# A change to a kernel

A Trainium2 kernel in raw Bass. Each change is traced through the code before it is run; then its result is given, and at the end why.

## The inputs

From the reference program:

~~~python
kernel_name = 'mk_dlrm_tower_d1_rec_r8_75a49c'
~~~

The reference program's inputs, by name, type and shape:

~~~text
dense_ctx: float32 [1024, 16]
ids: int32 [1024, 26]
tbl_0: float32 [12500, 32]
tbl_1: float32 [1250, 32]
tbl_2: float32 [1250, 32]
tbl_3: float32 [125000, 32]
tbl_4: float32 [1000, 32]
tbl_5: float32 [125000, 32]
tbl_6: float32 [125000, 32]
tbl_7: float32 [1000, 32]
tbl_8: float32 [12500, 32]
tbl_9: float32 [1000, 32]
tbl_10: float32 [1000, 32]
tbl_11: float32 [125000, 32]
tbl_12: float32 [12500, 32]
tbl_13: float32 [12500, 32]
tbl_14: float32 [1000, 32]
tbl_15: float32 [125000, 32]
tbl_16: float32 [125000, 32]
tbl_17: float32 [1000, 32]
tbl_18: float32 [1000, 32]
tbl_19: float32 [1250, 32]
tbl_20: float32 [125000, 32]
tbl_21: float32 [1000, 32]
tbl_22: float32 [12500, 32]
tbl_23: float32 [1000, 32]
tbl_24: float32 [12500, 32]
tbl_25: float32 [1000, 32]
W_top1: float32 [272, 512]
b_top1: float32 [512]
W_top2: float32 [512, 256]
b_top2: float32 [256]
W_top3: float32 [256, 1]
L0_rec_W1: float32 [128, 26, 26]
L0_rec_b1: float32 [128]
L0_rec_W2: float32 [128, 128, 26]
L0_rec_b2: float32 [128]
~~~

## The kernel

This version passes the check below. Lines that stand in the diff are not repeated here, as marked.

~~~python
from contextlib import ExitStack
import concourse.bass as bass
from concourse import mybir
F32 = mybir.dt.float32
# ... lines 5 to 11 stand in the diff
    H = w1.shape[0]
# ... lines 13 to 56 stand in the diff
        bias1 = sb("bias1", [P, C1])
# ... lines 58 to 92 stand in the diff
        slot_free = sem("slot_free")
        emb_ready = sem("emb_ready")
# ... lines 95 to 134 stand in the diff
            with nc.allow_non_contiguous_dma(reason="small vectors onto the partitions"):
# ... lines 136 to 153 stand in the diff
            pool.wait_ge(ident0, 1)
            nc.gpsimd.affine_select(out=ident[:], in_=ident[:], pattern=[[-1, P]], compare_op=ALU.not_equal,
                                    fill=1.0, base=0, channel_multiplier=1).then_inc(ident_ready, 1)
            pool.wait_ge(ids_in, 16)
            with pool.Fori(0, B // P // 2) as pair:
                for slot in range(2):
                    pool.wait_ge(slot_free, pair * 2 + slot + 1)
                    nc.gpsimd.tensor_copy(ids_now[:, slot, :], ids_all[:, bass.ds(pair * 2 + slot, 1), :]).then_inc(ids_copied, 1)
                    pool.wait_ge(ids_copied, pair * 2 + slot + 1)
                    pool.sem_inc(ids_passed, 1)
                    for f in range(NF):
                        nc.gpsimd.indirect_dma_start(
                            out=rows_e[:, slot, f * K:(f + 1) * K], out_offset=None, in_=tables[f],
                            in_offset=bass.IndirectOffsetOnAxis(ap=ids_now[:, slot, f:f + 1], axis=0),
# ... lines 168 to 249 stand in the diff
            def ring_bank():
                n = fill[0]
                fill[0] += 1
                if n >= 4:
                    pe.wait_ge(ring_drained, n - 3)
                return ring[n % 4]
            pe.wait_ge(ident_ready, 1)
            pe.wait_ge(w2_in, 16)
# ... lines 258 to 349 stand in the diff
                act.wait_ge(ring_full, n + 1)
                nc.scalar.activation(dst, ring[n % 4][0:rows, 0:cols], ACT.Copy).then_inc(ring_drained, 1)
            n = 0
            for c in range(n_w2t):
                w = min(4, NF - 4 * c) * H
# ... lines 355 to 404 stand in the diff
def kernel(**inputs):
    import numpy as _np
    import concourse.bacc as _bacc
    from concourse import mybir as _mybir
    from concourse.bass_utils import run_bass_kernel_spmd as _run
    nc = _bacc.Bacc("TRN2", target_bir_lowering=False, num_devices=1)
    arrays, aps = {}, {}
    for name in _INS:
        a = _np.ascontiguousarray(inputs[name])
# ... lines 414 to 421 stand in the diff
~~~

## The check

Each version is built for the chip and then run in the instruction-level simulator with its race detector on. The run must end, and the outputs must be finite and agree with the reference within bounds. A version can fail by a data race, a semaphore race, a deadlock, NaN or inf, wrong values, a read of memory that it has not written, or a refusal by the build. The simulator fills memory that was never written with NaN and refuses most reads of bytes that still belong to an earlier tile. The race detector takes semaphore waits and drains, with what follows from them, as order. Queue order serves between TensorE's matmuls and transposes, except in the row-tile case below; on another engine it does not order a compute instruction's write after an earlier compute instruction's read, whatever the distance. It also counts as data races, when nothing orders them, two engines on one PSUM bank and 32-partition quadrant, reads included; two matmuls from different row tiles of one tiling mode into one bank and quadrant; and two Pool instructions in which different Q7 cores both read or both write the same 16 partitions, the cores being counted from each operand's start partition. A wait on an engine's compute instruction covers its earlier compute instructions. Most reads of SBUF or PSUM bytes last written under another tensor's name are refused, padding included.

## Change 1, to the kernel above

~~~diff
--- before.py
+++ after.py
@@ -5,7 +5,7 @@
 I32 = mybir.dt.int32
 ALU = mybir.AluOpType
 ACT = mybir.ActivationFunctionType
-def build_tower(nc, dense, ids, tables, w_top1, b_top1, w_top2, b_top2, w_top3, w1, b1, w2, b2, out):
+def build_tower(nc, dense, ids, tables, w_top1, b_top1, w_top2, b_top2, w_top3, w1, b1, w2, b2, out, gram_rows):
     B, DC = dense.shape
     NF = len(tables)
     K = tables[0].shape[1]
@@ -13,44 +13,71 @@
     N1, N2 = w_top1.shape[1], w_top2.shape[1]
     P = 128
     Q = P // K
-    GF = NF // 2
-    ND = (GF + 1) // 2
-    NP = GF * ND
-    R = NP + 1 + GF
+    NA, NU, NT = 11, 6, 9
+    NB = NU + NT
+    U0, T0 = NA, NA + NU
+    def n_pairs(n):
+        return n * (n + 1) // 2
+    PA, PB, PT = n_pairs(NA), n_pairs(NB), n_pairs(NT)
+    ONE_ROW = PA
+    T_ROW = PA + 1
+    CUBIC_ROWS = T_ROW + PT
+    ROWS = (PB, CUBIC_ROWS + NA)
+    L0, L1 = 1 + NA + NU, NF
+    COLS = L0 + L1
+    WRAP_A, WRAP_T = NA // 2, NT // 2
+    SLOT_B = NA + WRAP_A
+    SLOT_T = SLOT_B + NB + NU
+    SLOTS = SLOT_B + 2 * NB + WRAP_T
+    SLOT_L = WRAP_A
+    l_order = [(WRAP_A + i) % NA for i in range(NA)] + list(range(NA, NF))
+    C_BB = 0
+    C_AA = C_BB + PB
+    C_B1 = C_AA + PA
+    C_TT = C_B1 + 1
+    C_AB = C_TT + PT
+    C_TU = C_AB + NA * NB
+    C_UU = C_TU + NT * NU
+    RW = C_UU + NU * NU
     UB = 16
+    UNITS = 4
     BT = P // Q
-    HB = 512
-    HALVES, TILES = B // HB, HB // P
+    HB = 256
+    BLOCKS = B // HB - 1
     QUAD = 4
-    RW = 2 * NP + 1 + GF * GF
-    AB = 2 * NP + 1
-    FX = GF + ND - 1
-    GROWS = NF + GF
-    GRAMS = GROWS * GF
-    NG = -(-GRAMS // P)
-    GC = -(-GRAMS // NG)
-    G_LAST = GRAMS - (NG - 1) * GC
+    GRAMS = NA * NF
+    GC = 96
+    NG = -(-GRAMS // GC)
     C1, C2 = N1 // P, N2 // P
-    FILLS_T = TILES * (BT // QUAD) * 2
-    FILLS_H = FILLS_T + C1
-    assert K == 32 and NG == 4 and GF % 2 == 1 and NF == 2 * GF and H == P and FILLS_H % 4 == 0
+    FILLS_T = BT // QUAD * 2
+    VOFF = [(0, l_order[i]) for i in range(NA + NU)] + [(1, f) for f in l_order]
+    NV = len(VOFF)
+    assert K == 32 and NF == NA + NB and NA % 2 and NB % 2 and NT % 2 and H == P
+    assert RW <= 512 and COLS == NV + 1 and NG == 3 and PB >= CUBIC_ROWS and C_AA + PB <= RW
     with ExitStack() as ctx:
         def sb(name, shape, dt=F32):
             return ctx.enter_context(nc.sbuf_tensor(name, shape, dt))
         def sem(name):
             return ctx.enter_context(nc.semaphore(name))
-        moments = sb("moments", [P, 2 * NF * HB])
-        cubic_w = sb("cubic_w", [NP + 1, 2 * NF, H])
-        pairs = sb("pairs", [P, 2, UB, 2, R])
-        block_e = sb("block_e", [P, 2, UB, Q, NF])
+        big = sb("big", [P, NF * RW])
+        moments = big[:, 0:COLS * HB]
+        cin_w = big[:, :]
+        cubic_w = sb("cubic_w", [P, NV, H])
+        pairs = sb("pairs", [P, UNITS, UB, sum(ROWS)])
+        block_e = sb("block_e", [P, UNITS, UB, Q, 1 + NF])
         rows_e = sb("rows_e", [P, 2, NF * K])
-        emb_t = sb("emb_t", [P, 2 * FX, BT])
-        gram = sb("gram", [P, NG, HB])
-        gram_w = sb("gram_w", [P, NG, H])
+        emb_t = sb("emb_t", [P, SLOTS, BT])
+        gram = sb("gram", [GC, NG, HB])
+        gram_w = sb("gram_w", [PB, NG + 1, H])
         wt1 = sb("wt1", [P, 3, N1])
         wt2 = sb("wt2", [P, C1, N2])
         wt3 = sb("wt3", [P, C2])
-        dense_t = sb("dense_t", [DC, B])
+        dense_y = sb("dense_y", [P, B])
+        dense_t = dense_y[0:DC, :]
+        y_all = dense_y[32:33, :]
+        z_sb = sb("z_sb", [P, 2, HB])
+        h1_sb = sb("h1_sb", [P, C1, HB])
+        h2_sb = sb("h2_sb", [P, C2, HB])
         ids_all = sb("ids_all", [P, B // P, NF], I32)
         ids_now = sb("ids_now", [P, 2, NF], I32)
         ident = sb("ident", [P, P])
@@ -58,35 +85,32 @@
         bias2 = sb("bias2", [P, C2])
         bias_in = sb("bias_in", [P, 2])
         bias_z = sb("bias_z", [P, 2])
-        y_row = gram[0:1, 0, :]
         ring = [ctx.enter_context(nc.psum_tensor(f"ring{i}", [P, 512], F32)) for i in range(4)]
         z_bank = [ctx.enter_context(nc.psum_tensor(f"z_bank{i}", [P, 512], F32)) for i in range(2)]
         h2_bank = [ctx.enter_context(nc.psum_tensor(f"h2_bank{i}", [P, 512], F32)) for i in range(2)]
-        class Region:
-            def __init__(self):
-                self.at = 0
-            def take(self, n):
-                self.at += n
-                return moments[:, self.at - n:self.at]
-        pre = Region()
-        w1_raw = pre.take(NF * NF)
-        w2_raw = pre.take(H * NF)
-        w2_t = pre.take(NF * H)
-        w1_sym = pre.take(RW)
-        gram_w_rows = pre.take(GROWS * GF)
-        cin_w = pre.take(NF * RW)
-        dense_rows = pre.take(B // P * DC).rearrange("p (t c) -> p t c", c=DC)
-        mlp = Region()
-        z_sb = mlp.take(2 * HB)
-        h1_sb = mlp.take(C1 * HB)
-        h2_sb = mlp.take(C2 * HB)
+        late_units = pairs[:, 2:4].rearrange("p u b r -> p (u b r)")
+        taken = [0]
+        def take(n):
+            taken[0] += n
+            return late_units[:, taken[0] - n:taken[0]]
+        w1_raw = take(NF * NF)
+        w2_t = take(NF * H)
+        w1_sym = take(RW)
+        gram_w_rows = take(GRAMS)
+        dense_rows = take(B // P * DC).rearrange("p (t c) -> p t c", c=DC)
+        w2_raw = cubic_w[:].rearrange("p v h -> p (v h)")[:, 0:H * NF]
+        pairs_flat = [pairs[:, u].rearrange("p b r -> p (b r)") for u in range(UNITS)]
+        block_flat = [block_e[:, u].rearrange("p b q f -> p (b q f)") for u in range(UNITS)]
+        RS = sum(ROWS)
+        QS = 1 + NF
+        emb = emb_t[:].rearrange("p s b -> p (s b)")
         def view(base, off, *dims):
             return bass.AP(base.tensor, base.offset + off, [list(base.ap[0])] + [list(d) for d in dims])
         ids_in = sem("ids_in")
         w1_in, w2_in, b_in, dense_in = sem("w1_in"), sem("w2_in"), sem("b_in"), sem("dense_in")
         mlp_w_in = sem("mlp_w_in")
         gathered = [sem("gathered0"), sem("gathered1")]
-        gram_in = sem("gram_in")
+        gram_out, gram_in = sem("gram_out"), sem("gram_in")
         y_out = sem("y_out")
         ident0, ident_ready, ids_copied = sem("ident0"), sem("ident_ready"), sem("ids_copied")
         ids_passed = sem("ids_passed")
@@ -95,40 +119,44 @@
         unit_ready = sem("unit_ready")
         w1_sym_ready, gram_rows_ready = sem("w1_sym_ready"), sem("gram_rows_ready")
         sym_step, cin_w_ready, bias_ready = sem("sym_step"), sem("cin_w_ready"), sem("bias_ready")
-        zeroed = sem("zeroed")
-        unit_free = sem("unit_free")
+        begun = sem("begun")
         ring_full = sem("ring_full")
         z_full, h2_full, y_full = sem("z_full"), sem("h2_full"), sem("y_full")
         ring_drained = sem("ring_drained")
         z_ready, h2_ready, y_ready = sem("z_ready"), sem("h2_ready"), sem("y_ready")
         n_w2t = -(-NF // 4)
-        n_dense = B // HB
-        n_gw = 1
-        n_v = 2 * NF // 4
-        first_w2t = 0
-        first_gw = first_w2t + n_w2t
-        first_dense = first_gw + n_gw
+        n_dense = B // 512
+        n_v = -(-NV // 4)
+        first_gw = n_w2t
+        first_dense = first_gw + 1
         first_cin = first_dense + n_dense
         first_v = first_cin + NF
         first_main = first_v + n_v
-        def rotations(d):
-            if d == 0:
-                return [(0, GF, 0)]
-            return [(0, GF - d, 0), (GF - d, d, GF)]
-        def gram_runs(lo, hi):
-            cut = (lo // GC + 1) * GC
-            return [(lo, hi)] if hi <= cut else [(lo, cut), (cut, hi)]
-        UNIT_OPS = 3 + Q
-        GRAM_DMAS = sum(len(gram_runs(r * GF, r * GF + GF)) for r in range(GROWS))
+        FILLS_B = 2 * FILLS_T + C1
+        assert FILLS_B % 4 == 0 and (FILLS_T + C1) % 4 == 0
+        CONSTS = 2 * UNITS + UNITS * Q
+        UNIT_OPS = 4 + Q
+        def full_block(i):
+            return dict(fills=i * FILLS_B, units=i * 4, blocks=i, tile=i * 2, tiles=2)
+        def tile_block(i):
+            return dict(fills=BLOCKS * FILLS_B + i * (FILLS_T + C1), units=BLOCKS * 4 + i * 2, blocks=BLOCKS + i,
+                        tile=BLOCKS * 2 + i, tiles=1)
+        def dense_at(at, w):
+            return slice(at, at + w) if isinstance(at, int) else bass.ds(at, w)
+        N_SYM = sum(1 + 2 * (n // 2) for n in (NA, NB, NT)) + 4
+        N_FIRST = sum(1 + 2 * (n // 2) for n in (NA, NB)) + NT + NB - 1
+        N_SECOND = sum(2 * (n // 2) for n in (NA, NB)) + NT - 1
+        def rotations(n, d):
+            return [(0, n, 0)] if d == 0 else [(0, n - d, 0), (n - d, d, n)]
         block = ctx.enter_context(nc.Block())
         @block.sync
         def _(sp):
             sp.dma_start(ids_all[:], ids.rearrange("(t p) f -> p t f", p=P)).then_inc(ids_in, 16)
             sp.dma_start(w2_raw, w2.rearrange("h i l -> h (i l)")).then_inc(w2_in, 16)
             sp.dma_start(w1_raw, w1.rearrange("h i j -> h (i j)")).then_inc(w1_in, 16)
-            sp.dma_start(dense_rows, dense.rearrange("(t p) c -> p t c", p=P)).then_inc(dense_in, 16)
             sp.dma_start(bias_in[:, 0:1], b1.rearrange("(h a) -> h a", a=1)).then_inc(b_in, 16)
             sp.dma_start(bias_in[:, 1:2], b2.rearrange("(h a) -> h a", a=1)).then_inc(b_in, 16)
+            sp.dma_start(dense_rows, dense.rearrange("(t p) c -> p t c", p=P)).then_inc(dense_in, 16)
             sp.dma_start(wt1[:, 0:2, :], w_top1[0:2 * P, :].rearrange("(c p) n -> p c n", p=P)).then_inc(mlp_w_in, 16)
             sp.dma_start(wt1[0:DC, 2, :], w_top1[2 * P:2 * P + DC, :]).then_inc(mlp_w_in, 16)
             sp.dma_start(wt2[:], w_top2.rearrange("(c p) n -> p c n", p=P)).then_inc(mlp_w_in, 16)
@@ -136,18 +164,23 @@
                 sp.dma_start(wt3[:], w_top3.rearrange("(c p) a -> p (c a)", p=P)).then_inc(mlp_w_in, 16)
                 sp.dma_start(bias1[:], b_top1.rearrange("(c p) -> p c", p=P)).then_inc(mlp_w_in, 16)
                 sp.dma_start(bias2[:], b_top2.rearrange("(c p) -> p c", p=P)).then_inc(mlp_w_in, 16)
-            with sp.Fori(0, HALVES) as half:
-                row0 = sp.snap(half * HB)
-                sp.wait_ge(ring_drained, half * FILLS_H + first_main + FILLS_T)
-                for r in range(GROWS):
-                    group, field = (0, r) if r < NF else (1, r - GF)
-                    src = moments[NP + 1:R, (group * NF + field) * HB:(group * NF + field + 1) * HB]
-                    for lo, hi in gram_runs(r * GF, r * GF + GF):
-                        dst = gram[lo % GC:lo % GC + hi - lo, lo // GC, :]
-                        sp.dma_start(dst, src[lo - r * GF:hi - r * GF, :]).then_inc(gram_in, 16)
-                sp.wait_ge(y_ready, half + 1)
-                sp.dma_start(out.rearrange("b a -> a b")[:, bass.ds(row0, HB)], y_row).then_inc(y_out, 16)
-            sp.wait_ge(y_out, 16 * HALVES)
+            def stack_gram(k):
+                w = k["tiles"] * P
+                sp.wait_ge(ring_drained, k["fills"] + first_main + k["tiles"] * FILLS_T)
+                src = view(moments[CUBIC_ROWS:ROWS[1]], L0 * HB, [HB, NF], [1, w])
+                sp.dma_start(gram_rows[:, :, 0:w], src).then_inc(gram_out, 16)
+                sp.wait_ge(gram_out, k["blocks"] * 16 + 16)
+                rows = gram_rows.rearrange("i l b -> (i l) b")
+                for c in range(NG):
+                    n = min(GC, GRAMS - c * GC)
+                    sp.dma_start(gram[0:n, c, 0:w], rows[c * GC:c * GC + n, 0:w]).then_inc(gram_in, 16)
+            with sp.Fori(0, BLOCKS) as i:
+                stack_gram(full_block(i))
+            for i in range(2):
+                stack_gram(tile_block(i))
+            sp.wait_ge(y_ready, BLOCKS + 2)
+            sp.dma_start(out.rearrange("b a -> a b"), y_all).then_inc(y_out, 16)
+            sp.wait_ge(y_out, 16)
         @block.gpsimd
         def _(pool):
             nc.gpsimd.memset(ident[:], 0.0).then_inc(ident0, 1)
@@ -168,82 +201,105 @@
                         ).then_inc(gathered[slot], 16)
         @block.vector
         def _(dve):
-            for u in range(2):
-                nc.vector.memset(block_e[:, u], 0.0).then_inc(zeroed, 1)
-                nc.vector.memset(pairs[:, u, :, :, NP:NP + 1], 1.0).then_inc(slot_free, 1)
+            def add(dst, a, b, signal):
+                nc.vector.tensor_tensor(dst, a, b, ALU.add).then_inc(signal, 1)
+            def copy(dst, src, signal):
+                nc.vector.tensor_copy(dst, src).then_inc(signal, 1)
+            def constants(u):
+                nc.vector.memset(block_e[:, u], 0.0).then_inc(unit_ready, 1)
+                nc.vector.memset(pairs[:, u, :, PB + ONE_ROW:PB + ONE_ROW + 1], 1.0).then_inc(unit_ready, 1)
+            def diagonal_ones(u):
+                for q in range(Q):
+                    nc.vector.memset(block_e[q * K:(q + 1) * K, u, :, q, 0:1], 1.0).then_inc(unit_ready, 1)
             dve.wait_ge(w1_in, 16)
             dve.wait_ge(b_in, 32)
-            nc.vector.tensor_copy(view(w1_sym, NP, [1, 1]), bias_in[:, 0:1]).then_inc(w1_sym_ready, 1)
-            nc.vector.tensor_tensor(view(w1_sym, AB, [GF, GF], [1, GF]), view(w1_raw, GF, [NF, GF], [1, GF]),
-                                    view(w1_raw, GF * NF, [1, GF], [NF, GF]), ALU.add).then_inc(w1_sym_ready, 1)
-            for g in range(2):
-                at, f0 = (0, 0) if g == 0 else (NP + 1, GF)
-                nc.vector.tensor_copy(view(w1_sym, at, [1, GF]),
-                                      view(w1_raw, f0 * (NF + 1), [NF + 1, GF])).then_inc(w1_sym_ready, 1)
-                for d in range(1, ND):
-                    for i, n, back in rotations(d):
-                        a, b = f0 + i, f0 + i + d - back
-                        nc.vector.tensor_tensor(view(w1_sym, at + d * GF + i, [1, n]),
-                                                view(w1_raw, a * NF + b, [NF + 1, n]),
-                                                view(w1_raw, b * NF + a, [NF + 1, n]), ALU.add).then_inc(w1_sym_ready, 1)
-            nc.vector.tensor_copy(view(gram_w_rows, 0, [GF, GF], [1, GF]),
-                                  view(w1_raw, 0, [1, GF], [NF, GF])).then_inc(gram_rows_ready, 1)
-            nc.vector.tensor_tensor(view(gram_w_rows, GF * GF, [GF, GF], [1, GF]), view(w1_raw, GF, [1, GF], [NF, GF]),
-                                    view(w1_raw, GF * NF, [NF, GF], [1, GF]), ALU.add).then_inc(gram_rows_ready, 1)
-            nc.vector.tensor_copy(view(gram_w_rows, NF * GF, [GF, GF], [1, GF]),
-                                  view(w1_raw, GF * NF + GF, [1, GF], [NF, GF])).then_inc(gram_rows_ready, 1)
+            for at, n, f0 in ((C_BB, NB, U0), (C_AA, NA, 0), (C_TT, NT, T0)):
+                copy(view(w1_sym, at, [1, n]), view(w1_raw, f0 * (NF + 1), [NF + 1, n]), w1_sym_ready)
+                for d in range(1, n // 2 + 1):
+                    for i, m, wrap in rotations(n, d):
+                        a, b = f0 + i, f0 + i + d - wrap
+                        add(view(w1_sym, at + d * n + i, [1, m]), view(w1_raw, a * NF + b, [NF + 1, m]),
+                            view(w1_raw, b * NF + a, [NF + 1, m]), w1_sym_ready)
+            copy(view(w1_sym, C_B1, [1, 1]), bias_in[:, 0:1], w1_sym_ready)
+            add(view(w1_sym, C_AB, [NB, NA], [1, NB]), view(w1_raw, U0, [NF, NA], [1, NB]),
+                view(w1_raw, U0 * NF, [1, NA], [NF, NB]), w1_sym_ready)
+            add(view(w1_sym, C_TU, [NU, NT], [1, NU]), view(w1_raw, T0 * NF + U0, [NF, NT], [1, NU]),
+                view(w1_raw, U0 * NF + T0, [1, NT], [NF, NU]), w1_sym_ready)
+            copy(view(w1_sym, C_UU, [NU, NU], [1, NU]), view(w1_raw, U0 * NF + U0, [NF, NU], [1, NU]), w1_sym_ready)
+            first = NA - WRAP_A
+            copy(view(gram_w_rows, 0, [NF, NA], [1, first]), view(w1_raw, WRAP_A, [NF, NA], [1, first]), gram_rows_ready)
+            copy(view(gram_w_rows, first, [NF, NA], [1, WRAP_A]), view(w1_raw, 0, [NF, NA], [1, WRAP_A]), gram_rows_ready)
+            add(view(gram_w_rows, NA, [NF, NA], [1, NB]), view(w1_raw, U0, [NF, NA], [1, NB]),
+                view(w1_raw, U0 * NF, [1, NA], [NF, NB]), gram_rows_ready)
             nc.vector.tensor_scalar(bias_z[:], bias_in[:], float(K), None, ALU.mult).then_inc(bias_ready, 1)
+            for u in range(2):
+                constants(u)
             dve.wait_ge(ring_drained, first_cin + NF)
-            steps = 0
-            for term in range(2):
-                for g in range(2):
-                    l0, at, f0 = (GF, 0, 0) if g == 0 else (0, NP + 1, GF)
-                    xs, ls = (GF, 1) if g == 0 else (1, GF)
-                    for d in range(ND):
-                        if term == 1 and d == 0:
-                            continue
-                        for i, n, back in rotations(d):
-                            j = i + d - back
-                            last, kept = (j, i) if term == 0 else (i, j)
-                            dst = view(cin_w, l0 * RW + at + d * GF + i, [RW, GF], [1, n])
-                            src = view(cin_w, (f0 + last) * RW + AB + kept * xs, [ls, GF], [RW + xs, n])
-                            nc.vector.tensor_tensor(dst, dst, src, ALU.add).then_inc(
-                                sym_step if term == 0 else cin_w_ready, 1)
-                            steps += term == 0
-                if term == 0:
-                    dve.wait_ge(sym_step, steps)
-            dve.wait_ge(zeroed, 2)
-            with dve.Fori(0, HALVES) as half:
-                for tile in range(TILES):
-                    slot = tile % 2
-                    dve.wait_ge(gathered[slot], half * (16 * NF * TILES // 2) + 16 * NF * (tile // 2 + 1))
-                    dve.wait_ge(unit_ready, half * (TILES * 2 * UNIT_OPS) + tile * (2 * UNIT_OPS))
-                    for g in range(2):
-                        for dst, n in ((g * FX, GF), (g * FX + GF, ND - 1)):
-                            ins = nc.vector.transpose(view(emb_t[:], dst * BT, [1, n * BT]),
-                                                      rows_e[:, slot, g * GF * K:(g * GF + n) * K])
-                            ins.then_inc(emb_ready if dst + n < 2 * FX else slot_free, 1)
-                    dve.wait_ge(emb_ready, half * (TILES * 3) + tile * 3 + 3)
-                    dve.wait_ge(slot_free, half * TILES + tile + 3)
-                    for u in range(2):
-                        v = tile * 2 + u
-                        dve.wait_ge(unit_free, half * (TILES * 2 + 1) + (v if v >= 2 else 0))
-                        b0 = u * UB
-                        pb = pairs[:, u].rearrange("p b g r -> p (b g r)")
-                        for g in range(2):
+            def fold(dst, src, signal):
+                add(dst, dst, src, signal)
+            def first_pass(sig):
+                for n, at, own0, l0, nl, ls, xs in ((NA, C_AA, 0, U0, NB, 1, NB), (NB, C_BB, U0, 0, NA, NB, 1)):
+                    for d in range(n // 2 + 1):
+                        for i, m, wrap in rotations(n, d):
+                            j = i + d - wrap
+                            fold(view(cin_w, l0 * RW + at + d * n + i, [RW, nl], [1, m]),
+                                 view(cin_w, (own0 + j) * RW + C_AB + i * xs, [ls, nl], [RW + xs, m]), sig)
+                for d in range(NT):
+                    fold(tu_cell(d), view(cin_w, (T0 + d) * RW + C_TU, [1, NU], [RW + NU, NT - d]), sig)
+                for e in range(1, NB):
+                    u_lo, u_hi = max(0, NU - e), min(NU - 1, NB - 1 - e)
+                    at = e * NB + u_lo if e <= NB // 2 else (NB - e) * NB + e + u_lo
+                    m = u_hi - u_lo + 1
+                    fold(view(cin_w, U0 * RW + C_BB + at, [RW, NU], [1, m]),
+                         view(cin_w, (U0 + e + u_lo) * RW + C_UU + u_lo, [NU, NU], [RW + 1, m]), sig)
+            def tu_cell(d):
+                at = d * NB + NU if d <= NB // 2 else (NB - d) * NB + NU + d
+                return view(cin_w, U0 * RW + C_BB + at, [RW, NU], [1, NT - d])
+            def second_pass(sig):
+                for n, at, own0, l0, nl, ls, xs in ((NA, C_AA, 0, U0, NB, 1, NB), (NB, C_BB, U0, 0, NA, NB, 1)):
+                    for d in range(1, n // 2 + 1):
+                        for i, m, wrap in rotations(n, d):
+                            j = i + d - wrap
+                            fold(view(cin_w, l0 * RW + at + d * n + i, [RW, nl], [1, m]),
+                                 view(cin_w, (own0 + i) * RW + C_AB + j * xs, [ls, nl], [RW + xs, m]), sig)
+                for d in range(1, NT):
+                    fold(tu_cell(d), view(cin_w, T0 * RW + C_TU + d * NU, [1, NU], [RW + NU, NT - d]), sig)
+            first_pass(sym_step)
+            dve.wait_ge(sym_step, N_FIRST)
+            second_pass(cin_w_ready)
+            for u in range(2):
+                diagonal_ones(u)
+            for u in range(2, UNITS):
+                constants(u)
+            dve.wait_ge(unit_ready, CONSTS - 2 * Q)
+            for u in range(2, UNITS):
+                diagonal_ones(u)
+            with dve.Fori(0, B // P // 2) as pair:
+                for slot in range(2):
+                    dve.wait_ge(gathered[slot], pair * (16 * NF) + 16 * NF)
+                    dve.wait_ge(unit_ready, pair * (4 * UNIT_OPS) + CONSTS + slot * 2 * UNIT_OPS)
+                    for dst, f, n, signal in ((0, 0, NA, emb_ready), (NA, 0, WRAP_A, emb_ready), (SLOT_B, U0, NB, emb_ready),
+                                              (SLOT_B + NB, U0, NB, emb_ready), (SLOT_B + 2 * NB, T0, WRAP_T, slot_free)):
+                        nc.vector.transpose(view(emb, dst * BT, [1, n * BT]),
+                                            rows_e[:, slot, f * K:(f + n) * K]).then_inc(signal, 1)
+                    dve.wait_ge(emb_ready, pair * 8 + slot * 4 + 4)
+                    dve.wait_ge(slot_free, pair * 2 + slot + 3)
+                    for h in range(2):
+                        u = slot * 2 + h
+                        dve.wait_ge(begun, pair * 5 + u + 1)
+                        b0 = h * UB
+                        pb, be = pairs_flat[u], block_flat[u]
+                        for at, n, s in ((0, NB, SLOT_B), (PB, NA, 0), (PB + T_ROW, NT, SLOT_T)):
                             nc.vector.tensor_tensor(
-                                view(pb, g * R, [2 * R, UB], [GF, ND], [1, GF]),
-                                view(emb_t[:], g * FX * BT + b0, [1, UB], [0, ND], [BT, GF]),
-                                view(emb_t[:], g * FX * BT + b0, [1, UB], [BT, ND], [BT, GF]),
+                                view(pb, at, [RS, UB], [n, n // 2 + 1], [1, n]),
+                                view(emb, s * BT + b0, [1, UB], [0, n // 2 + 1], [BT, n]),
+                                view(emb, s * BT + b0, [1, UB], [BT, n // 2 + 1], [BT, n]),
                                 ALU.mult).then_inc(unit_ready, 1)
-                        nc.vector.tensor_copy(view(pb, NP + 1, [2 * R, UB], [R, 2], [1, GF]),
-                                              view(emb_t[:], b0, [1, UB], [FX * BT, 2], [BT, GF])).then_inc(unit_ready, 1)
+                        copy(view(pb, PB + CUBIC_ROWS, [RS, UB], [1, NA]), view(emb, b0, [1, UB], [BT, NA]), unit_ready)
                         for q in range(Q):
                             part = slice(q * K, (q + 1) * K)
-                            ins = nc.vector.tensor_copy(
-                                view(block_e[part, u].rearrange("p b q f -> p (b q f)"), q * NF, [Q * NF, UB], [GF, 2], [1, GF]),
-                                view(emb_t[part], b0, [1, UB], [FX * BT, 2], [BT, GF]))
-                            ins.then_inc(unit_ready, 1)
+                            copy(view(be[part], q * QS + 1, [Q * QS, UB], [1, NF]),
+                                 view(emb[part], SLOT_L * BT + b0, [1, UB], [BT, NF]), unit_ready)
         @block.tensor
         def _(pe):
             fill = [0]
@@ -258,92 +314,109 @@
             w2v = w2_raw.rearrange("h (i l) -> h i l", l=NF)
             for c in range(n_w2t):
                 bank = ring_bank()
-                fs = range(4 * c, min(4 * c + 4, NF))
-                for f in fs:
+                for f in range(4 * c, min(4 * c + 4, NF)):
                     mm = nc.tensor.transpose(bank[:, (f % 4) * H:(f % 4 + 1) * H], w2v[:, :, f], ident[:])
+                    if f % 4 == 0 and c < UNITS:
+                        mm.then_inc(begun, 1)
                 mm.then_inc(ring_full, 1)
             pe.wait_ge(gram_rows_ready, 3)
+            pe.wait_ge(w1_sym_ready, N_SYM)
             bank = ring_bank()
             for c in range(NG):
                 n = min(GC, GRAMS - c * GC)
-                mm = nc.tensor.transpose(bank[0:n, c * H:(c + 1) * H], gram_w_rows[:, c * GC:c * GC + n], ident[:])
-            mm.then_inc(ring_full, 1)
+                nc.tensor.transpose(bank[0:n, c * H:(c + 1) * H], gram_w_rows[:, c * GC:c * GC + n], ident[:])
+            nc.tensor.transpose(bank[0:PB, NG * H:(NG + 1) * H], w1_sym[:, C_BB:C_BB + PB], ident[:]).then_inc(ring_full, 1)
             pe.wait_ge(dense_in, 16)
             for c in range(n_dense):
                 bank = ring_bank()
-                for t in range(TILES):
-                    mm = nc.tensor.transpose(bank[0:DC, t * P:(t + 1) * P], dense_rows[:, c * TILES + t, :], ident[:])
+                for t in range(4):
+                    mm = nc.tensor.transpose(bank[0:DC, t * P:(t + 1) * P], dense_rows[:, c * 4 + t, :], ident[:])
                 mm.then_inc(ring_full, 1)
-            pe.wait_ge(w1_sym_ready, 4 + 4 * (ND - 1))
             for f in range(NF):
                 bank = ring_bank()
                 nc.tensor.matmul(bank[:, 0:RW], w2_t[:, f * H:(f + 1) * H], w1_sym,
                                  start=True, stop=True).then_inc(ring_full, 1)
-            n_sym = 2 * 2 * (ND - 1)
-            pe.wait_ge(cin_w_ready, n_sym)
+            pe.wait_ge(cin_w_ready, N_SECOND)
             for c in range(n_v):
                 bank = ring_bank()
-                for v in range(4 * c, 4 * c + 4):
-                    g, f = v // NF, v % NF
-                    at = f * RW + g * (NP + 1)
-                    mm = nc.tensor.transpose(bank[0:NP + 1, (v % 4) * H:(v % 4 + 1) * H],
-                                             cin_w[:, at:at + NP + 1], ident[:])
+                for v in range(4 * c, min(4 * c + 4, NV)):
+                    g, f = VOFF[v]
+                    at = f * RW + (C_BB if g == 0 else C_AA)
+                    mm = nc.tensor.transpose(bank[0:PB, (v % 4) * H:(v % 4 + 1) * H], cin_w[:, at:at + PB], ident[:])
                 mm.then_inc(ring_full, 1)
-            pe.wait_ge(mlp_w_in, 16 * 6)
-            with pe.Fori(0, HALVES) as half:
-                with pe.Fori(0, TILES) as tile:
-                    for u in range(2):
-                        pe.wait_ge(unit_ready, half * (TILES * 2 * UNIT_OPS) + tile * (2 * UNIT_OPS) + (u + 1) * UNIT_OPS)
-                        for quad in range(UB // QUAD):
-                            for g in range(2):
-                                n = first_main + (u * (UB // QUAD) + quad) * 2 + g
-                                bank = ring[n % 4]
-                                pe.wait_ge(ring_drained, half * FILLS_H + tile * (FILLS_T // TILES) + n - 3)
-                                for b in range(quad * QUAD, (quad + 1) * QUAD):
-                                    mm = nc.tensor.matmul(bank[0:R, b % QUAD * Q * NF:(b % QUAD + 1) * Q * NF],
-                                                          pairs[:, u, b, g, :],
-                                                          block_e[:, u, b].rearrange("p q f -> p (q f)"),
-                                                          start=True, stop=True)
-                                    if quad == g == b == 0:
-                                        mm.then_inc(unit_free, 1)
-                                mm.then_inc(ring_full, 1)
-                pe.wait_ge(ring_drained, half * FILLS_H + first_main + FILLS_T)
-                pe.wait_ge(y_ready, half)
-                for v in range(2 * NF):
-                    rows = NP + 1 if v < NF else NP
-                    mm = nc.tensor.matmul(z_bank[1][:, :], cubic_w[0:rows, v, :], moments[0:rows, v * HB:(v + 1) * HB],
-                                          start=(v == 0), stop=(v == 2 * NF - 1))
+            def unit_moments(k, tile_n, u, h):
+                pe.wait_ge(unit_ready, k["units"] * UNIT_OPS + (tile_n * 2 + h + 1) * UNIT_OPS + CONSTS)
+                for quad in range(UB // QUAD):
+                    for g in range(2):
+                        n = first_main + tile_n * FILLS_T + h * (FILLS_T // 2) + quad * 2 + g
+                        bank = ring[n % 4]
+                        pe.wait_ge(ring_drained, k["fills"] + n - 3)
+                        cols = L0 if g == 0 else L1
+                        for b in range(quad * QUAD, (quad + 1) * QUAD):
+                            at = b % QUAD * Q * cols
+                            mm = nc.tensor.matmul(bank[0:ROWS[g], at:at + Q * cols],
+                                                  pairs[:, u, b, 0:PB] if g == 0 else pairs[:, u, b, PB:RS],
+                                                  view(block_flat[u], b * Q * QS + g, [QS, Q], [1, cols]),
+                                                  start=True, stop=True)
+                            if quad == g == b == 0:
+                                mm.then_inc(begun, 1)
+                        mm.then_inc(ring_full, 1)
+            def block_layers(k):
+                w = k["tiles"] * P
+                moments_done = first_main + k["tiles"] * FILLS_T
+                pe.wait_ge(ring_drained, k["fills"] + moments_done)
+                for v in range(NV):
+                    g, f = VOFF[v]
+                    rows = PB if g == 0 else (CUBIC_ROWS if f >= T0 else T_ROW)
+                    mm = nc.tensor.matmul(z_bank[1][:, 0:w], cubic_w[0:rows, v, :], moments[0:rows, (v + 1) * HB:(v + 1) * HB + w],
+                                          start=(v == 0), stop=(v == NV - 1))
                     if v == 0:
-                        mm.then_inc(unit_free, 1)
+                        mm.then_inc(begun, 1)
                 mm.then_inc(z_full, 1)
-                pe.wait_ge(gram_in, half * (16 * GRAM_DMAS) + 16 * GRAM_DMAS)
+                nc.tensor.matmul(z_bank[0][:, 0:w], gram_w[0:PB, NG, :], moments[0:PB, 0:w], start=True, stop=False)
+                pe.wait_ge(gram_in, k["blocks"] * (16 * NG) + 16 * NG)
                 for c in range(NG):
                     rows = min(GC, GRAMS - c * GC)
-                    mm = nc.tensor.matmul(z_bank[0][:, :], gram_w[0:rows, c, :], gram[0:rows, c, :],
-                                          start=(c == 0), stop=(c == NG - 1))
+                    mm = nc.tensor.matmul(z_bank[0][:, 0:w], gram_w[0:rows, c, :], gram[0:rows, c, 0:w],
+                                          start=False, stop=(c == NG - 1))
                 mm.then_inc(z_full, 1)
-                pe.wait_ge(z_ready, half * 2 + 2)
-                for m in range(C1):
-                    n = first_main + FILLS_T + m
-                    bank = ring[n % 4]
-                    pe.wait_ge(ring_drained, half * FILLS_H + n - 3)
-                    cols = slice(m * P, (m + 1) * P)
-                    for c in range(2):
-                        nc.tensor.matmul(bank[:, :], wt1[:, c, cols], z_sb[:, c * HB:(c + 1) * HB], start=(c == 0), stop=False)
-                    nc.tensor.matmul(bank[:, :], wt1[0:DC, 2, cols], dense_t[:, bass.ds(half * HB, HB)],
-                                     start=False, stop=True).then_inc(ring_full, 1)
-                for m in range(C2):
-                    for c in range(C1):
-                        if m == 0:
-                            pe.wait_ge(ring_drained, half * FILLS_H + first_main + FILLS_T + c + 1)
-                        mm = nc.tensor.matmul(h2_bank[m][:, :], wt2[:, c, m * P:(m + 1) * P], h1_sb[:, c * HB:(c + 1) * HB],
+                for part in range(3):
+                    if part:
+                        pe.wait_ge(z_ready, k["blocks"] * 2 + part)
+                    for m in range(C1):
+                        bank = ring[(moments_done + m) % 4]
+                        cols = slice(m * P, (m + 1) * P)
+                        if part == 0:
+                            lhs, rhs = wt1[0:DC, 2, cols], dense_t[:, dense_at(k["tile"] * P, w)]
+                        else:
+                            lhs, rhs = wt1[:, 2 - part, cols], z_sb[:, 2 - part, 0:w]
+                        mm = nc.tensor.matmul(bank[:, 0:w], lhs, rhs, start=(part == 0), stop=(part == 2))
+                        if part == 2:
+                            mm.then_inc(ring_full, 1)
+                for c in range(C1):
+                    pe.wait_ge(ring_drained, k["fills"] + moments_done + c + 1)
+                    for m in range(C2):
+                        mm = nc.tensor.matmul(h2_bank[m][:, 0:w], wt2[:, c, m * P:(m + 1) * P], h1_sb[:, c, 0:w],
                                               start=(c == 0), stop=(c == C1 - 1))
-                    mm.then_inc(h2_full, 1)
+                        if c == C1 - 1:
+                            mm.then_inc(h2_full, 1)
                 for c in range(C2):
-                    pe.wait_ge(h2_ready, half * C2 + c + 1)
-                    mm = nc.tensor.matmul(z_bank[1][0:1, :], wt3[:, c:c + 1], h2_sb[:, c * HB:(c + 1) * HB],
+                    pe.wait_ge(h2_ready, k["blocks"] * C2 + c + 1)
+                    mm = nc.tensor.matmul(z_bank[1][32:33, 0:w], wt3[:, c:c + 1], h2_sb[:, c, 0:w],
                                           start=(c == 0), stop=(c == C2 - 1))
                 mm.then_inc(y_full, 1)
+            pe.wait_ge(mlp_w_in, 16 * 6)
+            with pe.Fori(0, BLOCKS) as i:
+                k = full_block(i)
+                for tile in range(2):
+                    for h in range(2):
+                        unit_moments(k, tile, tile * 2 + h, h)
+                block_layers(k)
+            for i in range(2):
+                k = tile_block(i)
+                for h in range(2):
+                    unit_moments(k, 0, i * 2 + h, h)
+                block_layers(k)
         @block.scalar
         def _(act):
             def drain(n, dst, rows, cols):
@@ -355,50 +428,61 @@
                 drain(n, w2_t[:, 4 * c * H:4 * c * H + w], P, w)
                 n += 1
             act.wait_ge(ring_full, n + 1)
-            nc.scalar.activation(gram_w[0:GC, 0:NG - 1, :], ring[n % 4][0:GC, 0:(NG - 1) * H].rearrange(
-                "p (c h) -> p c h", h=H), ACT.Copy)
-            nc.scalar.activation(gram_w[0:G_LAST, NG - 1, :], ring[n % 4][0:G_LAST, (NG - 1) * H:NG * H],
-                                 ACT.Copy).then_inc(ring_drained, 1)
+            for c in range(NG):
+                rows = min(GC, GRAMS - c * GC)
+                nc.scalar.activation(gram_w[0:rows, c, :], ring[n % 4][0:rows, c * H:(c + 1) * H], ACT.Copy)
+            nc.scalar.activation(gram_w[0:PB, NG, :], ring[n % 4][0:PB, NG * H:(NG + 1) * H], ACT.Copy).then_inc(ring_drained, 1)
             n += 1
             for c in range(n_dense):
-                drain(n, dense_t[:, c * HB:(c + 1) * HB], DC, HB)
+                drain(n, dense_t[:, c * 512:(c + 1) * 512], DC, 512)
                 n += 1
             for f in range(NF):
                 drain(n, cin_w[:, f * RW:(f + 1) * RW], P, RW)
                 n += 1
             cw = cubic_w[:].rearrange("p v h -> p (v h)")
             for c in range(n_v):
-                drain(n, cw[:, 4 * c * H:(4 * c + 4) * H], NP + 1, 4 * H)
+                w = min(4, NV - 4 * c) * H
+                drain(n, cw[0:PB, 4 * c * H:4 * c * H + w], PB, w)
                 n += 1
+            def tile_moments(k, tile_n):
+                for h in range(2):
+                    for quad in range(UB // QUAD):
+                        for g in range(2):
+                            n = first_main + tile_n * FILLS_T + h * (FILLS_T // 2) + quad * 2 + g
+                            cols, rows = (L0, L1)[g], ROWS[g]
+                            act.wait_ge(ring_full, k["fills"] + n + 1)
+                            dst = view(moments[0:rows], g * L0 * HB + tile_n * P + h * UB + quad * QUAD, [BT, Q], [HB, cols], [1, QUAD])
+                            src = view(ring[n % 4][0:rows, :], 0, [cols, Q], [1, cols], [Q * cols, QUAD])
+                            nc.scalar.activation(dst, src, ACT.Copy).then_inc(ring_drained, 1)
+            def block_layers(k):
+                w = k["tiles"] * P
+                moments_done = first_main + k["tiles"] * FILLS_T
+                for c in (1, 0):
+                    act.wait_ge(z_full, k["blocks"] * 2 + 2 - c)
+                    nc.scalar.activation(z_sb[:, c, 0:w], z_bank[c][:, 0:w], ACT.Identity,
+                                         bias=bias_z[:, c:c + 1]).then_inc(z_ready, 1)
+                for m in range(C1):
+                    n = moments_done + m
+                    act.wait_ge(ring_full, k["fills"] + n + 1)
+                    nc.scalar.activation(h1_sb[:, m, 0:w], ring[n % 4][:, 0:w], ACT.Relu,
+                                         bias=bias1[:, m:m + 1]).then_inc(ring_drained, 1)
+                for m in range(C2):
+                    act.wait_ge(h2_full, k["blocks"] * C2 + m + 1)
+                    nc.scalar.activation(h2_sb[:, m, 0:w], h2_bank[m][:, 0:w], ACT.Relu,
+                                         bias=bias2[:, m:m + 1]).then_inc(h2_ready, 1)
+                act.wait_ge(y_full, k["blocks"] + 1)
+                nc.scalar.activation(y_all[:, dense_at(k["tile"] * P, w)], z_bank[1][32:33, 0:w], ACT.Copy).then_inc(y_ready, 1)
             act.wait_ge(bias_ready, 1)
             act.wait_ge(mlp_w_in, 16 * 6)
-            with act.Fori(0, HALVES) as half:
-                act.wait_ge(y_out, half * 16)
-                with act.Fori(0, TILES) as tile:
-                    for u in range(2):
-                        for quad in range(UB // QUAD):
-                            for g in range(2):
-                                n = first_main + (u * (UB // QUAD) + quad) * 2 + g
-                                act.wait_ge(ring_full, half * FILLS_H + tile * (FILLS_T // TILES) + n + 1)
-                                dst = moments[0:R, bass.ds(tile * P + (g * NF * HB + u * UB + quad * QUAD), HB * (NF - 1) + P - BT + QUAD)]
-                                dst = view(dst, 0, [BT, Q], [HB, NF], [1, QUAD])
-                                src = view(ring[n % 4][0:R, :], 0, [NF, Q], [1, NF], [Q * NF, QUAD])
-                                nc.scalar.activation(dst, src, ACT.Copy).then_inc(ring_drained, 1)
-                act.wait_ge(z_full, half * 2 + 2)
-                for c, bank in ((1, z_bank[1]), (0, z_bank[0])):
-                    nc.scalar.activation(z_sb[:, c * HB:(c + 1) * HB], bank[:, :], ACT.Identity,
-                                         bias=bias_z[:, c:c + 1]).then_inc(z_ready, 1)
-                for m in range(C1):
-                    n = first_main + FILLS_T + m
-                    act.wait_ge(ring_full, half * FILLS_H + n + 1)
-                    nc.scalar.activation(h1_sb[:, m * HB:(m + 1) * HB], ring[n % 4][:, :], ACT.Relu,
-                                         bias=bias1[:, m:m + 1]).then_inc(ring_drained, 1)
-                for m in range(C2):
-                    act.wait_ge(h2_full, half * C2 + m + 1)
-                    nc.scalar.activation(h2_sb[:, m * HB:(m + 1) * HB], h2_bank[m][:, :], ACT.Relu,
-                                         bias=bias2[:, m:m + 1]).then_inc(h2_ready, 1)
-                act.wait_ge(y_full, half + 1)
-                nc.scalar.activation(y_row, z_bank[1][0:1, :], ACT.Copy).then_inc(y_ready, 1)
+            with act.Fori(0, BLOCKS) as i:
+                k = full_block(i)
+                for tile in range(2):
+                    tile_moments(k, tile)
+                block_layers(k)
+            for i in range(2):
+                k = tile_block(i)
+                tile_moments(k, 0)
+                block_layers(k)
 _TABLES = [f"tbl_{f}" for f in range(26)]
 _INS = ["dense_ctx", "ids"] + _TABLES + ["W_top1", "b_top1", "W_top2", "b_top2", "W_top3",
                                          "L0_rec_W1", "L0_rec_b1", "L0_rec_W2", "L0_rec_b2"]
@@ -414,8 +498,9 @@
         arrays[f"in_{name}_dram"] = a
         aps[name] = nc.dram_tensor(f"in_{name}_dram", a.shape, _mybir.dt.from_np(a.dtype), kind="ExternalInput").ap()
     out = nc.dram_tensor("out_0_dram", (inputs["dense_ctx"].shape[0], 1), _mybir.dt.float32, kind="ExternalOutput").ap()
+    gram_rows = nc.dram_tensor("gram_rows", (11, 26, 256), _mybir.dt.float32, kind="Internal").ap()
     build_tower(nc, aps["dense_ctx"], aps["ids"], [aps[t] for t in _TABLES], aps["W_top1"], aps["b_top1"],
                 aps["W_top2"], aps["b_top2"], aps["W_top3"], aps["L0_rec_W1"], aps["L0_rec_b1"],
-                aps["L0_rec_W2"], aps["L0_rec_b2"], out)
+                aps["L0_rec_W2"], aps["L0_rec_b2"], out, gram_rows)
     r = _run(nc, [arrays], core_ids=[0])
     return r.results[0]["out_0_dram"]
~~~

### Trace

1. The diff, hunk by hunk.
   - Signature and constants: adds `gram_rows`, NA=11, NU=6, NT=9, NB=15, HB=256, UNITS=4, RW and the fill counts.
   - Allocations: `big` replaces `moments`, with `cin_w` a view of it. `pairs` and `block_e` get four units, and `dense_y`, `z_sb`, `h1_sb`, `h2_sb` are new. Scratch moves into `pairs[:, 2:4]` and `cubic_w`.
   - Semaphores: `zeroed` and `unit_free` go; `begun` and `gram_out` come. Counts N_SYM, N_FIRST, N_SECOND, CONSTS are new.
   - SP: the gram goes through DRAM, and there is one output DMA at the end.
   - DVE: new constants, weight folding, transposes and products.
   - PE and ACT: new block structure, `z_bank[1][32:33]` for y.
   - Host: `gram_rows` as an Internal DRAM tensor.

2. Constants. PA=66, PB=120, PT=45; T_ROW=67, CUBIC_ROWS=112, ROWS=(120,123). L0=18, L1=26, COLS=44. C_AA=120, C_B1=186, C_TT=187, C_AB=232, C_TU=397, C_UU=451, RW=487. NV=43 and 43+1=44. GRAMS=286 gives NG=3. C_AA+PB=240. All printed asserts on these hold. FILLS_T=16; the old `FILLS_H % 4 == 0` makes C1 a multiple of 4, so the new fill asserts hold too.

3. Space. Two PSUM banks for `h2_bank` point to C2=2, and C1=4 is plausible. In bytes per partition: 50648 + 22016 + 62208 + 27648 + 6656 + 6400 + 3072 + 2048 = 180696. Adding 6144+4096+8 (weights), 2048+4096+2048 (z, h1, h2) and 760 (small ones) gives 199896. B is left out. The old total was 206080 without the two B terms, and B is a multiple of 512. At B=1024 those terms are 4096+832: old 211008, new 204824, under about 212,800. At B=2048 the old version would reach 215936 and not fit, so the passing version indicates B≤1024. Space closes.

4. Does the scratch in units 2 and 3 fit? There are 2·16·243=7776 elements. Taken: 676+3328+487+286=4777 plus (B/128)·DC. `y_all` starts at partition 32, so DC≤32 is intended and at most 256 more are taken. It fits, and all views bear the name `pairs`.

5. Are those scratch bytes overwritten early? `constants(2)` writes pair cells where w1_raw, w2_t, w1_sym and dense_rows lie. Before it stands `dve.wait_ge(ring_drained, first_cin + NF)`, which covers the PE readers of w2_t, w1_sym, gram_w_rows and dense_rows through ring_full. DVE's own reads of w1_raw are covered by `dve.wait_ge(sym_step, N_FIRST)`. For w2_raw in `cubic_w`, ACT's V drains follow ring_full increments after PE's transposes. These places are ordered.

6. Folding counts. The first pass issues 11+15+9+14=49 and N_FIRST=11+15+9+14=49. The second issues 10+14+8=32=N_SECOND. The w1_sym increments are 11+15+9+4=39=N_SYM. First-pass destinations: rows 11..25 in columns 120..185; rows 0..10 in 0..119; rows 11..16 in 0..119. Sources lie in C_AB, C_TU and C_UU. Can `tu_cell` meet the e loop? At d=8 it writes column 7·15+6+8=119; e=8 writes 113..118. Disjoint. At d=1 it starts at 21, and e=1 writes 15..20. Disjoint too. The second rewrite of `tu_cell` comes after the sym_step wait.

7. Unit constants. CONSTS=8+16=24. Before the last `diagonal_ones`, the increments are 4+8+4=16, and the wait asks 24-8=16. UNIT_OPS=3+1+4=8, matching three products, one copy and four block copies. `begun` gets four increments in the w2 transposes (c=0..3), so waits for 1..4 close in the first trip.

8. Pool's gather loop, untouched. `pool.wait_ge(slot_free, pair * 2 + slot + 1)` asks 1 at pair=0, slot=0, before `ids_now` is copied and any table row gathered. Who makes slot_free 1? In the old version it was `nc.vector.memset(pairs[:, u, :, :, NP:NP + 1], 1.0).then_inc(slot_free, 1)` for u=0,1, giving 2 starting credits. The diff removes that line.

9. Does a replacement exist? `constants(u)` signals unit_ready twice and `diagonal_ones` signals unit_ready. `add` and `copy` take a signal argument, and the calls give w1_sym_ready, gram_rows_ready, sym_step, cin_w_ready or unit_ready. The bias scaling signals bias_ready. SP signals only DMA semaphores. PE signals begun, ring_full, z_full, h2_full, y_full. ACT signals ring_drained, z_ready, h2_ready, y_ready. Pool signals ident0, ident_ready, ids_copied, ids_passed, gathered. The one remaining slot_free increment is in the transpose tuple `(SLOT_B + 2 * NB, T0, WRAP_T, slot_free)`.

10. Can that transpose run first? DVE at pair=0, slot=0 stands at `dve.wait_ge(gathered[slot], pair * (16 * NF) + 16 * NF)`, i.e. gathered[0] ≥ 416. Only Pool's indirect DMAs raise gathered[0], and those follow Pool's wait for slot_free ≥ 1. Pool waits for DVE and DVE for Pool, with slot_free = 0.

11. A cross-check from the DVE side: `dve.wait_ge(slot_free, pair * 2 + slot + 3)` asks 3 at the first tile. One transpose gives 1, so this wait also presumes two starting credits. The same shortage appears on both engines. The printed pieces and the hunks cover the kernel body without gap, so no unseen line supplies the increments.

12. Does anything fail earlier? The setup fills reach 47: 7+1+2+26+11 with n_dense=2. PE then waits at unit_ready ≥ 24+8=32, with 24 present; ACT waits at ring_full 48; SP at its ring_drained wait. The new operands look legal: y at PSUM partition 32, a 32-aligned start, copied by ACT to SBUF partition 32; the gram stack goes SBUF to DRAM to SBUF, and its second leg waits for gram_out. Outputs span at most 416 columns, inside one bank. No setup race was found in steps 5 to 7.

13. Weighing. The missing two credits on slot_free stop the kernel on every schedule before the first gather. The main-loop arithmetic is never reached. The forecast is a run that does not end: Pool at slot_free ≥ 1, DVE at gathered[0] ≥ 416, PE at unit_ready ≥ 32.

Verdict before the run: it deadlocks (chance of passing: 3 in 100).

### Result

The version deadlocked.

~~~text
DeadlockException: Deadlock detected!
simulate(): machine quiescent with 6 timeline(s) still parked — deadlock:
  Core 0: PL waits for DVE, DVE waits for PL.
  The program has branches, so an instruction said to be still to come may never run.
  Core 0: PL is stuck at I-1779 (FusedRegOps, just before kernel.py:194): slot_free (Sem115) is 0 and must be >= 1. DVE I-471 (StreamTranspose, kernel.py:283) would add 1, but comes 5 instructions after I-1782, where DVE is stuck; 1 more instruction would add to it.
  Core 0: DVE is stuck at I-1782 (FusedRegOps, just before kernel.py:283): gathered0 (Sem106) is 0 and must be >= 416. PL I-129 (DMACopy, kernel.py:198) would add 16, but comes 4 instructions after I-1779, where PL is stuck; 25 more instructions would add to it.
  Core 0: PE is stuck at I-1787 (FusedRegOps, just before kernel.py:357): unit_ready (Sem117) is 24 and must be >= 32. DVE I-487 (TensorTensor, kernel.py:293) would add 1, but comes 9 instructions after I-1782, where DVE is stuck; 31 more instructions would add to it.
  Core 0: ACT is stuck at I-1491 (Activation, kernel.py:456): ring_full (Sem124) is 47 and must be >= 48. PE I-724 (Matmult, kernel.py:357) would add 1, but comes 4 instructions after I-1787, where PE is stuck; 75 more instructions would add to it.
  Core 0: SP is stuck at I-74 (DMACopy, kernel.py:171): ring_drained (Sem128) is 47 and must be >= 79. ACT I-1491 (Activation, kernel.py:456) would add 1, but ACT is stuck at it; 75 more instructions would add to it.
~~~

## Trying a fix

Steps 8 to 11 found this fault: the change dropped the two starting credits. The message shows Pool at slot_free 0, needing 1, and DVE at gathered0 0, needing 416. The repair restores both credits on the `ONE_ROW` memsets of units 0 and 1 and lowers CONSTS to match.

~~~diff
--- before.py
+++ after.py
@@ -135,5 +135,5 @@
         FILLS_B = 2 * FILLS_T + C1
         assert FILLS_B % 4 == 0 and (FILLS_T + C1) % 4 == 0
-        CONSTS = 2 * UNITS + UNITS * Q
+        CONSTS = 2 * UNITS - 2 + UNITS * Q
         UNIT_OPS = 4 + Q
         def full_block(i):
@@ -208,5 +208,5 @@
             def constants(u):
                 nc.vector.memset(block_e[:, u], 0.0).then_inc(unit_ready, 1)
-                nc.vector.memset(pairs[:, u, :, PB + ONE_ROW:PB + ONE_ROW + 1], 1.0).then_inc(unit_ready, 1)
+                nc.vector.memset(pairs[:, u, :, PB + ONE_ROW:PB + ONE_ROW + 1], 1.0).then_inc(slot_free if u < 2 else unit_ready, 1)
             def diagonal_ones(u):
                 for q in range(Q):
~~~

Pool gets credits 1 and 2 before DVE first waits for a gather, and the later DVE wait for 3 closes with its transpose. CONSTS becomes 22; the wait before the last diagonals asks 14, the number then issued. The `begun`, ring and gram counts appear consistent through both tile blocks. The risk is a hidden error in weight folding or in the main loop, which has not yet run. Chance of passing: 84 in 100.

The patched version passed the check.

The run confirms that the kernel now ends with right outputs in the simulator; the patched version was not run on a chip. The patch cures the fault and adds no new wait. It gives up early gathers: both credits now follow `dve.wait_ge(w1_in, 16)` and the `w1_sym` work, where the old ones came first. By the code, two DVE `sem_inc` calls before that wait would avoid this and leave `CONSTS` alone; that form was not run. The two edits were tested only together.

## Why change 1 failed

The deciding rule comes from the code: a wait for more than its semaphore holds, whose only further increments lie behind itself, directly or through another engine's wait, never passes. Before the change, two memsets that depended on no gather supplied the first credits, which is sound because both halves of `rows_e` are empty at the start. A chip would hang too; the Trainium skill's page on debugging hangs names unsatisfiable semaphore waits as a usual cause (not run).

The trace in hindsight. Steps 8 to 10 decided it, and they hold. Step 11's cross-check against `+ 3` fits the two credits of the patched version. Step 12 forecast the parked values 47, 24 and 32 correctly but holds one false statement: "Outputs span at most 416 columns". The folding matmul writes `bank[:, 0:RW]` with RW = 487, and the transposes fill up to 512 columns of a bank, still within 512. Step 5 is wrong on what `constants(2)` overwrites: its cells in `late_units` end at 186 + 15·243 = 3831, so it touches only `w1_raw` and `w2_t`. The cells in `w1_sym` (from 4004), `gram_w_rows` and `dense_rows` are written by `constants(3)`, behind the same waits, so the ordering argument stands. Step 6 is wrong that e=1 writes 15..20: there u_lo = u_hi = 5, so it writes only column 20, still disjoint from d=1, which starts at 21. The passing run settles for the simulator the space sum, the scratch reuse and the folding order of steps 3 to 7.

To carry over. When a setup write is moved or replaced, check which semaphore its `then_inc` raised and whether any consumer relied on those increments as starting credits. Trace the first trip of a credit loop from zero, and check both sides' offsets against the credits given.
